# A change to a kernel

A Trainium2 kernel in raw Bass. Each change is traced through the code before it is run; then its result is given, and at the end why.

## The kernel

This version passes the check below. Parts that the changes do not touch are left out, as marked.

~~~python
import concourse.bass as bass
from concourse import mybir
from contextlib import ExitStack
F32 = mybir.dt.float32
BF16 = mybir.dt.bfloat16
I32 = mybir.dt.int32
ALU = mybir.AluOpType
ACT = mybir.ActivationFunctionType
AX = mybir.AxisListType
ds = bass.ds
P = 128
BIG = 1e30
# ... lines 13 to 16 left out
    def did(self, instruction):
        instruction.then_inc(self.sem, 1)
        self.n += 1
    def wait(self, n=None):
        self.eng.wait_ge(self.sem, self.n if n is None else n)
def build(nc, A, out):
    N = A["x"].shape[0]
    E = A["src"].shape[0]
    NB = -(-N // P)
    LAST = N - (NB - 1) * P
    ROW = 512
    Q = -(-E // ROW)
    TPR = ROW // P
    T = Q * TPR
    EP = Q * ROW
    LROW = E - (Q - 1) * ROW
    NT = A["L0_gnn_W_Q"].shape[0]
    ET = A["L0_gnn_W_edge"].shape[0]
    H = A["L1_gnn_g1_att_src"].shape[0]
    C = P // H
    H2 = 2 * H
    NW = NB * P
    NWP = NW + P
    KV = 2 * P
    SUP = 16
    GPS = SUP // TPR
    NSUP = T // SUP
    RS = NSUP // 2
    NG = -(-NB // 4)
    EPS = 1e-5
    HALF = 1536
    NGG = -(-NB // 3)
    PAIRS = T // 2
    PPS = SUP // 2
    UNIT = 2 * TPR
# ... lines 52 to 54 left out
    def dram(name, shape, dt=F32):
        return nc.dram_tensor(name, shape, dt).ap()
    kv_table = dram("kv_table", (N * ET, KV))
    v_spill = dram("v_spill", (NSUP, P, SUP * P))
    row_table = [dram(f"row_table{l}", (N, P)) for l in range(2)]
    rate_d = dram("rate_d", (2, EP))
# ... lines 61 to 67 stand in the diff
    hw_d = dram("hw_d", (P, NW))
    ctx = ExitStack()
    with ctx:
        def sb(name, shape, dt=F32):
            return ctx.enter_context(nc.sbuf_tensor(name, shape, dt))
        sems = {}
        def S(name):
            if name not in sems:
                sems[name] = ctx.enter_context(nc.semaphore(name))
            return sems[name]
        ps = ctx.enter_context(nc.psum_tensor("ps", [P, 8, 512], F32))
        def bank(i):
# ... lines 80 to 86 stand in the diff
            return node[0:Q, i * H * ROW:(i + n) * H * ROW].rearrange("p (h c) -> p h c", c=ROW)
        def cut(at, n):
            return ring[:, at:at + n]
        hTt = [cut(i * NW, NW) for i in range(NT)]
        KT = cut(NT * NW, NW)
        QT = cut((NT + 1) * NW, NWP)
        free0 = (NT + 1) * NW + NWP
        stg = [cut(free0 + i * ET * KV, ET * KV).rearrange("p (t f) -> p t f", f=KV) for i in range(2)]
        free1 = free0 + 2 * ET * KV
        eraw = ring[0:Q, free1:free1 + 6 * ROW].rearrange("p (a c) -> p a c", c=ROW)
# ... lines 97 to 116 stand in the diff
        ipw1 = weights[:, 0:KV]
        ipw2 = weights[:, KV:2 * KV].rearrange("p (a f) -> p a f", a=2)
        ipv = weights[:, 2 * KV:2 * KV + 5 * P]
        ident = sb("ident", [P, P])
        iota = sb("iota", [P, 2 * P])
# ... lines 122 to 128 left out
        contn = sb("contn", [Q, ROW], BF16)
# ... lines 130 to 133 left out
        rowf = sb("rowf", [H2, 3, Q])
        flags = sb("flags", [Q, 3, H2])
        carry = sb("carry", [H2, Q + 1])
        relT = sb("relT", [P, T])
        relbT = sb("relbT", [P, T])
        kvT = sb("kvT", [P, T], I32)
        srcT = sb("srcT", [P, T], I32)
        loT = sb("loT", [P, T], BF16)
        hiT = sb("hiT", [P, T], BF16)
        shiT = sb("shiT", [P, T], BF16)
# ... lines 144 to 150 stand in the diff
        mae = sb("mae", [P, NB, H2])
        ncol = sb("ncol", [P, NB, H2])
        nst = sb("nst", [P, NB, H2])
        al = sb("al", [P, NB, H2])
# ... lines 155 to 157 left out
        vec6 = sb("vec6", [P, 6, P])
# ... lines 159 to 165 left out
        wk2 = [wk[:, i * ROW:(i + 1) * ROW] for i in range(2)]
# ... lines 167 to 176 left out
        block = ctx.enter_context(nc.Block())
# ... lines 178 to 183 left out
        def bc(ap, axis, shape):
            return ap.unsqueeze(axis).to_broadcast(shape)
        @block.sync
        def _(sp):
            D, DP, DN, SR, TY, EW = [eraw[:, i, :] if i == 5 else eraw[:, i, :].bitcast(I32) for i in range(6)]
# ... lines 189 to 216 left out
            for l in range(2):
                sp.dma_start(starts_d[l].rearrange("(q c) h -> q (c h)", c=ROW), zero_rows).then_inc(S("zero_out"), 16)
# ... lines 219 to 225 stand in the diff
                if isinstance(b, int) and b == NB - 1:
                    sp.dma_start(kv_table[b * P * ET:N * ET, :].rearrange("(p t) f -> p t f", t=ET),
                                 stg[h][0:LAST, :, :]).then_inc(S(f"kv_out{h}"), 16)
# ... lines 229 to 239 stand in the diff
                    sp.wait_ge(S("m1"), (s - 1) * GPS)
                sp.dma_start(rateb[h], rate_d[:, ds(s * GPS * ROW, GPS * ROW)]).then_inc(S(f"rate_in{h}"), 16)
                sp.wait_ge(S(f"got{h}"), (i + 1) * 16 * SUP)
                sp.dma_start(v_spill[ds(s, 1), :, :].rearrange("a p (j f) -> p (a j) f", f=P),
                             kv_buf[h][:, :, P:KV]).then_inc(S(f"spill{h}"), 16)
                if not (first and h == 0):
                    ae_store(s - 1)
# ... lines 247 to 255 left out
            sp.wait_ge(S("ae_out"), 16 * NSUP)
            sp.wait_ge(S("sm0"), 1)
            sp.dma_start(scan_tile(0, 2), aedge_d.rearrange("h (q c) -> q h c", c=ROW)).then_inc(S("ae_in"), 16)
            for h in range(2):
                sp.wait_ge(S(f"spill{h}"), 16 * NSUP // 2)
# ... lines 261 to 267 stand in the diff
            sp.wait_ge(S("mae1"), 1)
            sp.dma_start(ends_d.rearrange("(q c) h -> q (c h)", c=ROW),
                         scan_tile(0, 2).rearrange("p h c -> p (h c)")).then_inc(S("ends_out"), 16)
# ... lines 271 to 285 left out
            for l in range(2):
# ... lines 287 to 298 left out
                def lo_in(i, h, first):
                    if not first:
                        sp.wait_ge(S("lo_oh"), 2 * i + (l * UNITS + h - 1))
                    sp.dma_start(src16[h][:, :], lo_d[:, ds((2 * i + h) * 2 * ROW, 2 * ROW)].to_broadcast([P, 2 * ROW])).then_inc(S(f"lo_in{h}"), 16)
                for h in range(2):
                    lo_in(0, h, True)
                with sp.Fori(1, UNITS // 2) as i:
                    for h in range(2):
# ... lines 307 to 320 stand in the diff
                sp.wait_ge(S("final"), g + 1)
                lo, hi = 4 * g, min(4 * g + 4, NB - 1)
                if hi > lo:
                    sp.dma_start(oa[:, lo:hi, :], nodes[0][:, lo:hi, :]).then_inc(S("out"), 16)
            sp.dma_start(ob, nodes[0][0:LAST, NB - 1, :]).then_inc(S("out"), 16)
# ... lines 326 to 328 left out
        def _(pool):
# ... lines 330 to 353 left out
            def walk1(i, h, first):
                s = 2 * i + h
                if not first:
                    pool.wait_ge(S(f"got{h}"), i * 16 * SUP)
                    pool.wait_ge(S("kT"), (s - 1) * GPS)
                    pool.wait_ge(S(f"spill{h}"), 16 * i)
                tick(2 * s)
                pool.tensor_copy(idx[:, h * SUP:(h + 1) * SUP], kvT[:, ds(s * SUP, SUP)]).then_inc(S("idx"), 1)
                pool.wait_ge(S("idx"), s + 1)
                tick(2 * s + 1)
                for j in range(SUP):
                    pool.indirect_dma_start(kv_buf[h][:, j, :], None, kv_table,
                                            bass.IndirectOffsetOnAxis(ap=idx[:, h * SUP + j:h * SUP + j + 1], axis=0)).then_inc(S(f"got{h}"), 16)
# ... lines 367 to 374 stand in the diff
            pool.wait_ge(S("ends_out"), 16)
            pool.wait_ge(S("endi"), 2)
            for b in range(NB):
                n = LAST if b == NB - 1 else P
                pool.indirect_dma_start(ncol[0:n, b, :], None, ends_d,
# ... lines 380 to 386 stand in the diff
                            pool.wait_ge(S(f"row{s}"), (2 * l + half) * 16 * SUP)
                    pool.tensor_copy(idx[:, :], srcT[:, half * RS * SUP:(half + 1) * RS * SUP]).then_inc(S("idx"), 1)
# ... lines 389 to 414 stand in the diff
                act.wait_ge(S("var"), k + 1)
                act.activation(rstd[:, :], rstd[:, :], ACT.Sqrt).then_inc(S("std"), 1)
            def turned(k, dst, scale=None, bias=None):
# ... lines 418 to 439 left out
            for i, (g, name) in enumerate((l, n) for l in (1, 2) for n in ("g{}_b", "n{}_w", "n{}_b")):
                act.dma_start(vec6[:, i, :], spread(A["L1_gnn_" + name.format(g)])).then_inc(S("w_in"), 16)
            root(0)
            turned(0, KT)
            for g in range(NG):
                n = min(512, NW - g * 512)
# ... lines 446 to 455 stand in the diff
            for h in range(2):
                kv(h, h, None)
            with act.Fori(1, (NB - 1) // 2) as i:
# ... lines 459 to 464 stand in the diff
                    f = first and gg < 2
                    act.wait_ge(S("kT"), g + 1)
                    if not f:
                        act.wait_ge(S("kq"), g - 1)
                    act.activation(kTb[gg % 2], bank(gg % 2), ACT.Copy).then_inc(S("kT_sb"), 1)
                    act.wait_ge(S("m1"), g + 1)
                    if not f:
                        act.wait_ge(S("m2"), g - 1)
                    act.activation(hid[gg % 2], bank(4), ACT.Relu, bias=tacol[:, 0:1]).then_inc(S("relu"), 1)
                    act.wait_ge(S("m2"), g + 1)
                    if not f:
                        act.wait_ge(S("m3"), g - 1)
                    act.activation(tw[gg % 2], bank(5), ACT.Tanh, bias=tacol[:, 1:2]).then_inc(S("tanh"), 1)
# ... lines 478 to 482 left out
            act.activation(scan_tile(0)[:, 0, :], scan_tile(0)[:, 0, :], ACT.Exp).then_inc(S("exp"), 1)
# ... lines 484 to 513 left out
                act.activation(scan_tile(2), scan_tile(2), ACT.Exp).then_inc(S("exp"), 1)
                act.wait_ge(S("elm"), 1 + l)
                act.activation(scan_tile(1), scan_tile(1), ACT.Exp).then_inc(S("exp"), 1)
# ... lines 517 to 522 left out
        def _(pe):
            def turn(k, came, blocks):
                for g in range(NG):
# ... lines 526 to 529 left out
                    nb = min(4, NB - 4 * g)
# ... lines 531 to 533 left out
            def carried(k, n, tile, back):
                pe.wait_ge(S("local"), k + 1)
                pe.transpose(bank(7)[0:n, 0:Q], tile[:, :, 0 if back else ROW - 1], ident[0:Q, 0:Q]).then_inc(S("carT"), 1)
                pe.wait_ge(S("carS"), k + 1)
                pe.transpose(bank(7)[0:Q, P:P + n], carry[0:n, 1:Q + 1] if back else carry[0:n, 0:Q],
                             ident[0:n, 0:n]).then_inc(S("carB"), 1)
# ... lines 540 to 542 left out
            for g in range(NG):
                pe.wait_ge(S("hTt"), NT if (g + 1) * 512 <= HALF else 2 * NT)
                if g >= 2:
                    pe.wait_ge(S("k_sb"), g - 1)
                n = min(512, NW - g * 512)
                for t in range(NT):
# ... lines 549 to 566 stand in the diff
                if b >= 2:
                    pe.wait_ge(S("kv_dve"), b - 1)
                    pe.wait_ge(S("kv_act"), b - 1)
                for half in range(2):
# ... lines 571 to 582 stand in the diff
            def walk1(i, first):
                for gg in range(2 * GPS):
                    h, g = gg // GPS, 2 * GPS * i + gg
                    if gg % GPS == 0:
                        pe.wait_ge(S(f"got{h}"), (i + 1) * 16 * SUP)
                        pe.wait_ge(S(f"rate_in{h}"), 16 * (i + 1))
                    if gg % 2 == 0:
                        _, w = nc.values_load_multi_w_load_instructions(
                            d0[0:1, ds(g * TPR, 2 * TPR)], engines=[mybir.EngineType.PE], min_val=0, max_val=NW,
                            skip_runtime_bounds_check_because="destinations are nodes")
# ... lines 593 to 608 left out
                    for j in range(TPR):
                        mm = pe.matmul(bank(2 + gg % 2)[:, j * P:(j + 1) * P], kTb[gg % 2][:, j * P:(j + 1) * P],
# ... lines 611 to 616 left out
                    pe.wait_ge(S("oh"), g + 1)
                    for j in range(TPR):
# ... lines 619 to 626 stand in the diff
            walk1(0, True)
            with pe.Fori(1, NSUP // 2) as i:
                walk1(i, False)
# ... lines 630 to 632 left out
            pe.wait_ge(S("ae"), Q)
            pe.matmul(bank(6)[:, 0:NB], tri[:, :], deg[:, :], start=True, stop=True)
# ... lines 635 to 641 stand in the diff
            carried(2, 1, scan_tile(1)[:, 0:1, :], False)
            carried(3, 1, scan_tile(2)[:, 0:1, :], True)
            pe.wait_ge(S("attn"), 1)
# ... lines 645 to 671 stand in the diff
            for g in range(-(-NB // 2)):
                if g >= 2:
                    pe.wait_ge(S("z_sb"), g - 1)
                for j in range(min(2, NB - 2 * g)):
                    b = 2 * g + j
                    mm = pe.matmul(bank(2 + g % 2)[:, j * KV:(j + 1) * KV], hT[:, b * P:(b + 1) * P], ipw1, start=True, stop=True)
# ... lines 678 to 681 left out
            for g in range(NG):
                if g >= 2:
                    pe.wait_ge(S("y_sb"), g - 1)
                for j in range(min(4, NB - 4 * g)):
                    b = 4 * g + j
                    for a in range(2):
                        mm = pe.matmul(bank(2 + g % 2)[:, j * P:(j + 1) * P], zT[a][:, b * P:(b + 1) * P], ipw2[:, a, :],
                                       start=(a == 0), stop=(a == 1))
                mm.then_inc(S("y"), 1)
            for l in range(2):
# ... lines 692 to 694 left out
                for g in range(NGG):
                    if l * NGG + g >= 2:
                        pe.wait_ge(S("hw"), l * NGG + g - 1)
                    for j in range(min(3, NB - 3 * g)):
                        b = 3 * g + j
                        mm = pe.matmul(bank(2 + (l * NGG + g) % 2)[:, j * (P + H2):(j + 1) * (P + H2)], hT[:, b * P:(b + 1) * P], Wx[:, :],
# ... lines 701 to 703 left out
                def sources(i, first):
                    for h in range(2):
# ... lines 706 to 709 left out
                        for j in range(UNIT):
                            for m in range(3):
                                mm = pe.matmul(bank(2 * h + j // TPR)[:, j % TPR * NB * H:(j % TPR + 1) * NB * H],
                                               oh16[h][:, j * P:(j + 1) * P], A3[:, m, :], start=(m == 0), stop=(m == 2))
                        mm.then_inc(S("apre"), 1)
# ... lines 715 to 739 stand in the diff
            carries = [0]
            roots = [0]
            def step(instruction):
                c.did(instruction)
                c.wait()
# ... lines 745 to 770 left out
            def running_sum(n, tile, data):
                scans(n, tile, cont[:, :], data, 0.0, SUM)
                carry_over(n, tile, pre[:, :], rowf[0:n, 0, :], 0.0, SUM, False)
# ... lines 774 to 822 left out
            def fl(t):
                return t.rearrange("p b f -> p (b f)")
# ... lines 825 to 864 left out
                    v.scalar_tensor_tensor(hTt[t][:, lo:hi], ntb[:, lo:hi], float(t), KT[:, lo:hi], ALU.is_equal, ALU.mult).then_inc(S("hTt"), 1)
            v.wait_ge(S("hTt"), 2 * NT)
            v.wait_ge(S("e_in"), 16 * N_E_IN)
            D, DP, DN, SR, TY, EW = [eraw[:, i, :] if i == 5 else eraw[:, i, :].bitcast(I32) for i in range(6)]
# ... lines 869 to 895 left out
            v.tensor_copy(ef[:, 8, 0:ROW // 2].bitcast(BF16), ef[:, 6, :]).then_inc(S("lo_ready"), 1)
            c.did(v.tensor_scalar(pen[:, :], cont[:, :], -1.0, BIG, ALU.add, ALU.mult))
            c.did(v.tensor_scalar(prepen[:, :], pre[:, :], -1.0, BIG, ALU.add, ALU.mult))
            c.wait()
# ... lines 900 to 922 stand in the diff
                    v.wait_ge(S(f"kv_out{h}"), 16 * i)
                v.tensor_copy(stg[h][:, 0:ET // 2, 0:P], bank(2 * h).rearrange("p (t f) -> p t f", f=P))
                v.tensor_copy(stg[h][:, :, P:KV], bc(bank(4 + h)[:, 0:P], 1, [P, ET, P])).then_inc(S("kv_dve"), 1)
            for h in range(2):
                kv(h, h, None)
            with v.Fori(1, (NB - 1) // 2) as i:
# ... lines 929 to 936 stand in the diff
                    if not (first and gg < 2):
                        v.wait_ge(S("hist"), g - 1)
                    v.tensor_tensor(ohh[gg % 2][:, 0:TPR, :], bc(iota16[:, 0:NB], 1, [P, TPR, NB]),
                                    bc(hiT[:, ds(g * TPR, TPR)], 2, [P, TPR, NB]), ALU.is_equal)
                    v.tensor_tensor(oh16[gg % 2][:, 0:ROW].rearrange("p (j f) -> p j f", f=P), bc(iota16[:, :], 1, [P, TPR, P]),
                                    bc(loT[:, ds(g * TPR, TPR)], 2, [P, TPR, P]), ALU.is_equal).then_inc(S("oh"), 1)
                    if not (first and gg < 1):
                        v.wait_ge(S("m3"), g)
                        if gg % GPS == 1 and not (first and gg < GPS):
                            v.wait_ge(S("ae_out"), 16 * (2 * i + gg // GPS))
                        v.tensor_copy(aeb[:, (gg - 1) % GPS * ROW:((gg - 1) % GPS + 1) * ROW], bank(6)[0:H2, :]).then_inc(S("ae"), 1)
                    v.wait_ge(S("kq"), g + 1)
# ... lines 949 to 955 stand in the diff
                walk1(i, False)
            v.wait_ge(S("m3"), Q)
            v.tensor_copy(aeb[:, (GPS - 1) * ROW:GPS * ROW], bank(6)[0:H2, :]).then_inc(S("ae"), 1)
# ... lines 959 to 964 left out
            v.tensor_scalar(endi[:, :], nb_[:, :], -1.0, None, ALU.add).then_inc(S("endi"), 1)
            v.tensor_tensor(starti[:, :], nb_[:, :], deg[:, :], ALU.subtract).then_inc(S("endi"), 1)
            X, M, Z = (scan_tile(i)[:, 0:1, :] for i in range(3))
# ... lines 968 to 973 left out
            v.wait_ge(S("exp"), 1)
            running_sum(1, M, lambda h: X[:, 0, :])
            from_ends(1, Z, lambda h: M[:, 0, :])
            step(v.tensor_scalar(Z[:, 0, :], Z[:, 0, :], 1e-10, None, ALU.add))
# ... lines 978 to 1007 stand in the diff
            step(v.tensor_scalar(nb_[:, :], deg[:, :], 1.0, None, ALU.max))
            step(v.reciprocal(nb_[:, :], nb_[:, :]))
            step(v.tensor_tensor(mae[:, :, :], ncol[:, :, :], bc(nb_[:, :], 2, [P, NB, H2]), ALU.mult))
# ... lines 1011 to 1053 left out
            for l in range(2):
# ... lines 1055 to 1075 left out
                    step(v.tensor_tensor(a3r[:, :], a3r[:, :], A3[:, m, :], ALU.subtract))
                v.tensor_copy(A3[:, 2, :], a3r[:, :]).then_inc(S("A3"), 1)
# ... lines 1078 to 1084 stand in the diff
                        if not first:
                            v.wait_ge(S("prod"), u + (l * UNITS - 1))
                        v.tensor_tensor(ohh[h][:, :, :], bc(iota16[:, 0:NB], 1, [P, UNIT, NB]),
                                        bc(shiT[:, ds(u * UNIT, UNIT)], 2, [P, UNIT, NB]), ALU.is_equal).then_inc(S("hi_oh"), 1)
# ... lines 1089 to 1104 left out
                AD, L, X, M = (scan_tile(i) for i in range(4))
# ... lines 1106 to 1118 left out
                from_ends(H, M, lambda h: AD[:, h, :])
                step(v.tensor_tensor(M, M, L, ALU.max))
# ... lines 1121 to 1161 stand in the diff
                if l == 1:
                    v.wait_ge(S("x1_in"), 16)
# ... lines 1164 to 1197 left out
~~~

## The check

Each version is built for the chip and then run in the instruction-level simulator with its race detector on. The run must end, and the outputs must be finite and agree with the reference within bounds. A version can fail by a data race, a semaphore race, a deadlock, NaN or inf, wrong values, a read of memory that it has not written, or a refusal by the build. The simulator fills memory that was never written with NaN and refuses most reads of bytes that still belong to an earlier tile.

## Change 1, to the kernel above

~~~diff
--- before.py
+++ after.py
@@ -61,7 +61,6 @@
     aedge_d = dram("aedge_d", (H2, EP))
     ends_d = dram("ends_d", (EP, H2))
     starts_d = [dram(f"starts_d{l}", (EP, H2)) for l in range(2)]
-    loops_d = [dram(f"loops_d{l}", (EP, H2)) for l in range(2)]
     lo_d = dram("lo_d", (1, EP), BF16)
     x1_d = dram("x1_d", (P, NW))
     res_d = dram("res_d", (P, NW))
@@ -80,7 +79,7 @@
             return ps[:, i, :]
         acc = ps[:, :, :].rearrange("p b c -> p (b c)")[:, 0:NWP]
         ring = sb("ring", [P, RS * SUP * P])
-        weights = sb("weights", [P, (3 * NT + ET + 4) * P])
+        weights = sb("weights", [P, max((3 * NT + ET + 4) * P, T * H2)])
         node = sb("node", [P, 3 * NW])
         nodes = [node[:, i * NW:(i + 1) * NW].rearrange("p (b f) -> p b f", f=P) for i in range(3)]
         def scan_tile(i, n=1):
@@ -97,20 +96,23 @@
         assert free1 + 6 * ROW <= RS * SUP * P
         ef = node[0:Q, 0:10 * ROW].rearrange("p (a c) -> p a c", c=ROW)
         zero_rows = node[0:Q, 10 * ROW:10 * ROW + H2 * ROW]
-        kv_buf = [cut(i * SUP * KV, SUP * KV).rearrange("p (j f) -> p j f", f=KV) for i in range(2)]
-        at = 2 * SUP * KV
+        kv_buf = [cut(i, SUP * KV).rearrange("p (j f) -> p j f", f=KV) for i in (free0, 0)]
+        at = SUP * KV
         kTb = [cut(at + i * ROW, ROW) for i in range(2)]
         hid = [cut(at + (2 + i) * ROW, ROW) for i in range(2)]
         tw = [cut(at + (4 + i) * ROW, ROW) for i in range(2)]
         assert at + 6 * ROW <= (NT + 1) * NW
-        aeb = ring[0:H2, free0:free0 + GPS * ROW]
+        aeb = ring[0:H2, free1:free1 + GPS * ROW]
         rateb = [ring[0:2, at + 6 * ROW + i * GPS * ROW:at + 6 * ROW + (i + 1) * GPS * ROW] for i in range(2)]
         assert at + 6 * ROW + 2 * GPS * ROW <= (NT + 1) * NW
         v_buf = [cut(i * SUP * P, SUP * P).rearrange("p (j f) -> p j f", f=P) for i in range(2)]
+        onehots = [cut((1 + i) * SUP * 2 * P, SUP * 2 * P) for i in range(2)]
+        assert 2 * ET * KV == SUP * KV and 3 * SUP * 2 * P <= (NT + 1) * NW
         zt = cut(0, NB * KV).rearrange("p (b f) -> p b f", f=KV)
         zT = [cut(NB * KV + i * NW, NW) for i in range(2)]
         hT = cut(NB * KV + 2 * NW, NW)
         rows = ring[:, :].rearrange("p (s j f) -> p s j f", s=RS, f=P)
+        aT = weights[:, 0:T * H2].rearrange("p (t h) -> p t h", h=H2)
         wqkv = weights[:, 0:3 * NT * P].rearrange("p (m t f) -> p m t f", m=3, t=NT)
         wedge = weights[:, 3 * NT * P:(3 * NT + ET) * P]
         tmpw = weights[:, (3 * NT + ET) * P:(3 * NT + ET + 4) * P]
@@ -144,7 +146,7 @@
         idx = sb("idx", [P, RS * SUP], I32)
         d0 = sb("d0", [1, T], I32)
         b0 = sb("b0", [1, T], I32)
-        aT = sb("aT", [P, T, H])
+        sc = sb("sc", [P, T])
         endi = sb("endi", [P, NB], I32)
         starti = sb("starti", [P, NB], I32)
         deg = sb("deg", [P, NB])
@@ -219,7 +221,7 @@
             sp.wait_ge(S("lo_ready"), 1)
             sp.dma_start(lo_d.rearrange("a (q c) -> q (a c)", c=ROW), ef[:, 8, 0:ROW // 2].bitcast(BF16)).then_inc(S("lo_out"), 16)
             sp.wait_ge(S("rate_ready"), 1)
-            sp.dma_start(rate_d.rearrange("a (q c) -> q a c", c=ROW), ef[:, 0:2, :]).then_inc(S("rate_out"), 16)
+            sp.dma_start(rate_d.rearrange("a (q c) -> q a c", c=ROW), ef[:, 0:7:6, :]).then_inc(S("rate_out"), 16)
             def kv_store(b, h):
                 sp.wait_ge(S("kv_dve"), b + 1)
                 sp.wait_ge(S("kv_act"), b + 1)
@@ -229,11 +231,13 @@
                 else:
                     sp.dma_start(kv_table[ds(b * P * ET, P * ET), :].rearrange("(p t) f -> p t f", t=ET),
                                  stg[h][:, :, :]).then_inc(S(f"kv_out{h}"), 16)
+            sp.wait_ge(S("lo_out"), 16)
             sp.wait_ge(S("rate_out"), 16)
             with sp.Fori(0, (NB - 1) // 2) as i:
                 for h in range(2):
                     kv_store(2 * i + h, h)
             kv_store(NB - 1, 0)
+            sp.wait_ge(S("q"), NG)
             def walk1(i, h, first):
                 s = 2 * i + h
                 if not first:
@@ -261,7 +265,7 @@
             def walk2(i, h, first):
                 s = 2 * i + h
                 if not first:
-                    sp.wait_ge(S("sum"), (s - 1) * PPS)
+                    sp.wait_ge(S("sum"), s - 1)
                 sp.dma_start(v_buf[h], v_spill[ds(s, 1), :, :].rearrange("a p (j f) -> p (a j) f", f=P)).then_inc(S(f"v_in{h}"), 16)
             for h in range(2):
                 walk2(0, h, True)
@@ -307,14 +311,10 @@
                         lo_in(i, h, False)
                 sp.wait_ge(S("held"), l + 1)
                 sp.dma_start(scan_tile(3), aedge_d[l * H:(l + 1) * H, :].rearrange("h (q c) -> q h c", c=ROW)).then_inc(S("ael_in"), 16)
-                sp.wait_ge(S("el"), l + 1)
-                sp.dma_start(loops_d[l].rearrange("(q c) h -> q (c h)", c=ROW),
-                             scan_tile(2, 2).rearrange("p h c -> p (h c)")).then_inc(S("loop_out"), 16)
-                sp.wait_ge(S("loop_out"), 16 * (l + 1))
-                sp.wait_ge(S("wT"), H * (l + 1))
+                sp.wait_ge(S("wT"), H2 * (l + 1))
                 sp.dma_start(nodes[0].rearrange("p b f -> p (b f)"), res_d).then_inc(S("back_in"), 16)
                 sp.dma_start(nodes[1].rearrange("p b f -> p (b f)"), hw_d).then_inc(S("back_in"), 16)
-            sp.wait_ge(S("mixed"), 2)
+            sp.wait_ge(S("x1"), 3)
             sp.dma_start(nodes[1].rearrange("p b f -> p (b f)"), x1_d).then_inc(S("x1_in"), 16)
             oa, ob = node_blocks(out)
             for g in range(NG):
@@ -367,8 +367,10 @@
             pool.wait_ge(S("kv_out0"), 16 * (NB // 2 + 1))
             pool.wait_ge(S("kv_out1"), 16 * (NB // 2))
             pool.wait_ge(S("ef_sb"), 2)
-            for h in range(2):
-                walk1(0, h, True)
+            pool.wait_ge(S("rate_ready"), 1)
+            walk1(0, 0, True)
+            pool.wait_ge(S("q"), NG)
+            walk1(0, 1, True)
             with pool.Fori(1, NSUP // 2) as i:
                 for h in range(2):
                     walk1(i, h, False)
@@ -380,7 +382,6 @@
                                         bass.IndirectOffsetOnAxis(ap=endi[0:n, b:b + 1], axis=0)).then_inc(S("sums_in"), 16)
             for l in range(2):
                 pool.wait_ge(S("row_out"), 32 * (l + 1))
-                pool.memset(al[:, :, :], 0.0).then_inc(S("al0"), 1)
                 for half in range(2):
                     if l + half > 0:
                         for s in range(RS):
@@ -389,26 +390,19 @@
                     pool.wait_ge(S("idx"), NSUP + 2 * l + half + 1)
                     for s in range(RS):
                         if half:
-                            pool.wait_ge(S("sum"), (1 + l) * PAIRS + (s + 1) * PPS)
+                            pool.wait_ge(S("sum"), NSUP + l * PAIRS + (s + 1) * PPS)
                         for j in range(SUP):
                             pool.indirect_dma_start(rows[:, s, j, :], None, row_table[l],
                                                     bass.IndirectOffsetOnAxis(ap=idx[:, s * SUP + j:s * SUP + j + 1], axis=0)).then_inc(S(f"row{s}"), 16)
-                        if s > 0:
-                            continue
-                        if half == 0:
+                        if half == 0 and s == 0:
                             pool.wait_ge(S("nst"), 2 * (l + 1))
                             pool.wait_ge(S("zero_out"), 32)
                             for b in range(NB):
                                 n = LAST if b == NB - 1 else P
                                 pool.indirect_dma_start(starts_d[l], bass.IndirectOffsetOnAxis(ap=starti[0:n, b:b + 1], axis=0),
                                                         nst[0:n, b, :], None).then_inc(S("start_out"), 16)
-                        else:
-                            pool.wait_ge(S("loop_out"), 16 * (l + 1))
-                            pool.wait_ge(S("al0"), l + 1)
-                            for b in range(NB):
-                                n = LAST if b == NB - 1 else P
-                                pool.indirect_dma_start(al[0:n, b, :], None, loops_d[l],
-                                                        bass.IndirectOffsetOnAxis(ap=endi[0:n, b:b + 1], axis=0)).then_inc(S("al_in"), 16)
+                pool.wait_ge(S("back_in"), 32 * (l + 1))
+                pool.tensor_tensor(nodes[0], nodes[0], bc(vec6[:, 3 * l, :], 1, [P, NB, P]), ALU.add).then_inc(S("mixed"), 1)
         @block.scalar
         def _(act):
             def root(k):
@@ -446,10 +440,9 @@
                 act.wait_ge(S("k"), g + 1)
                 act.activation(KT[:, g * 512:g * 512 + n], bank(6 + g % 2)[:, 0:n], ACT.Copy).then_inc(S("k_sb"), 1)
             act.wait_ge(S("rvar"), 1)
-            act.activation(ef[:, 1, :], ef[:, 1, :], ACT.Sqrt).then_inc(S("rstd0"), 1)
+            act.activation(ef[:, 6, :], ef[:, 6, :], ACT.Sqrt).then_inc(S("rstd0"), 1)
             def kv(b, h, i):
                 act.wait_ge(S("kv"), b + 1)
-                act.activation(QT[:, ds(b * P, P)], bank(6 + h)[:, 0:P], ACT.Copy).then_inc(S("q_sb"), 1)
                 if i is not None:
                     act.wait_ge(S(f"kv_out{h}"), 16 * i)
                 act.activation(stg[h][:, ET // 2:ET, 0:P], bank(2 * h + 1).rearrange("p (t f) -> p t f", f=P), ACT.Copy).then_inc(S("kv_act"), 1)
@@ -459,6 +452,10 @@
                 for h in range(2):
                     kv(2 * i + h, h, i)
             kv(NB - 1, 0, (NB - 1) // 2)
+            for g in range(NG):
+                n = min(512, NW - g * 512)
+                act.wait_ge(S("q"), g + 1)
+                act.activation(QT[:, g * 512:g * 512 + n], bank(g % 2)[:, 0:n], ACT.Copy).then_inc(S("q_sb"), 1)
             def walk1(i, first):
                 for gg in range(2 * GPS):
                     g = 2 * GPS * i + gg
@@ -549,18 +546,8 @@
                     mm = pe.matmul(bank(6 + g % 2)[:, 0:n], wqkv[:, 0, t, :], hTt[t][:, g * 512:g * 512 + n],
                                    start=(t == 0), stop=(t == NT - 1))
                 mm.then_inc(S("k"), 1)
-            pe.wait_ge(S("ef"), 1)
             pe.wait_ge(S("tr_sb"), NG)
             pe.wait_ge(S("k_sb"), NG)
-            for a, e in enumerate((4, 1, 7, 5, 2, 3, 9)):
-                for k in range(TPR):
-                    t = pe.transpose(bank(a)[:, k * Q:(k + 1) * Q], ef[:, e, k * P:(k + 1) * P], ident[0:Q, 0:Q])
-                t.then_inc(S("efT"), 1)
-            pe.wait_ge(S("flags"), 1)
-            for a in range(3):
-                t = pe.transpose(bank(7)[0:H2, a * Q:(a + 1) * Q], flags[:, a, :], ident[0:Q, 0:Q])
-            t.then_inc(S("flT"), 1)
-            pe.wait_ge(S("ef_sb"), 8)
             pe.wait_ge(S("we"), 1)
             for b in range(NB):
                 h = b % 2
@@ -571,12 +558,31 @@
                     pe.matmul(bank(2 * h + half), KT[:, b * P:(b + 1) * P], wedge[:, half * 512:(half + 1) * 512],
                               start=True, stop=True)
                 for t in range(NT):
-                    pe.matmul(bank(4 + h)[:, 0:P], hTt[t][:, b * P:(b + 1) * P], wqkv[:, 2, t, :],
-                              start=(t == 0), stop=(t == NT - 1))
-                for t in range(NT):
-                    mm = pe.matmul(bank(6 + h)[:, 0:P], wqkv[:, 1, t, :], hTt[t][:, b * P:(b + 1) * P],
+                    mm = pe.matmul(bank(4 + h)[:, 0:P], hTt[t][:, b * P:(b + 1) * P], wqkv[:, 2, t, :],
                                    start=(t == 0), stop=(t == NT - 1))
                 mm.then_inc(S("kv"), 1)
+            pe.wait_ge(S("ef"), 1)
+            pe.wait_ge(S("kv_dve"), NB)
+            pe.wait_ge(S("kv_act"), NB)
+            for a, e in enumerate((4, 1, 7, 5, 2, 3, 9)):
+                for k in range(TPR):
+                    t = pe.transpose(bank(a)[:, k * Q:(k + 1) * Q], ef[:, e, k * P:(k + 1) * P], ident[0:Q, 0:Q])
+                t.then_inc(S("efT"), 1)
+            pe.wait_ge(S("flags"), 1)
+            for a in range(3):
+                t = pe.transpose(bank(7)[0:H2, a * Q:(a + 1) * Q], flags[:, a, :], ident[0:Q, 0:Q])
+            t.then_inc(S("flT"), 1)
+            for g in range(NG):
+                pe.wait_ge(S("ef_sb"), 2)
+                if g >= 2:
+                    pe.wait_ge(S("q_sb"), g - 1)
+                n = min(512, NW - g * 512)
+                for t in range(NT):
+                    mm = pe.matmul(bank(g % 2)[:, 0:n], wqkv[:, 1, t, :], hTt[t][:, g * 512:g * 512 + n],
+                                   start=(t == 0), stop=(t == NT - 1))
+                mm.then_inc(S("q"), 1)
+            pe.wait_ge(S("ef_sb"), 8)
+            pe.wait_ge(S("q_sb"), NG)
             def edge_terms(g, gg):
                 pe.wait_ge(S("tanh"), g + 1)
                 pe.matmul(bank(6)[0:H2, :], Wm[:, :, :].rearrange("p l h -> p (l h)"), tw[gg % 2], start=True, stop=True).then_inc(S("m3"), 1)
@@ -619,8 +625,6 @@
                         mm = pe.matmul(bank(7)[:, 0:NB], oh16[gg % 2][:, j * P:(j + 1) * P], ohh[gg % 2][:, j, :],
                                        start=(first and gg == 0 and j == 0), stop=False, skip_group_check=True)
                     mm.then_inc(S("hist"), 1)
-            pe.wait_ge(S("kv_act"), NB)
-            pe.wait_ge(S("kv_dve"), NB)
             pe.wait_ge(S("d0_in"), 16)
             pe.wait_ge(S("qtpad"), 1)
             pe.wait_ge(S("Wm"), 1)
@@ -635,7 +639,7 @@
             pe.matmul(bank(6)[:, 32:32 + NB], ones[:, :], deg[:, :], start=True, stop=True).then_inc(S("cum"), 1)
             pe.wait_ge(S("score"), Q)
             for k in range(TPR):
-                t = pe.transpose(bank(0)[0:Q, k * P:(k + 1) * P], aT[:, k:T:TPR, 0], ident[:, :])
+                t = pe.transpose(bank(0)[0:Q, k * P:(k + 1) * P], sc[:, k:T:TPR], ident[:, :])
             t.then_inc(S("scT"), 1)
             carried(0, 1, scan_tile(1)[:, 0:1, :], False)
             carried(1, 1, scan_tile(2)[:, 0:1, :], True)
@@ -645,27 +649,31 @@
             for k in range(TPR):
                 t = pe.transpose(bank(0)[:, k * Q:(k + 1) * Q], scan_tile(0)[:, 0, k * P:(k + 1) * P], ident[0:Q, 0:Q])
             t.then_inc(S("wb"), 1)
+            def blocks(t):
+                return nc.values_load_multi_w_load_instructions(
+                    b0[0:1, ds(t, 8)], engines=[mybir.EngineType.PE], min_val=0, max_val=NB - 1,
+                    skip_runtime_bounds_check_because="destinations are nodes")[1]
+            def sum_tile(block, onehot, row):
+                for half in range(2):
+                    mm = pe.matmul(acc[:, ds(block * P + half * P, P)], onehot[:, half * P:(half + 1) * P], row,
+                                   start=False, stop=True, skip_group_check=True)
+                return mm
+            pe.wait_ge(S("cleared"), 1)
+            def walk2(i, h):
+                s = 2 * i + h
+                pe.wait_ge(S(f"v_in{h}"), 16 * (i + 1))
+                pe.wait_ge(S("sel"), s + 1)
+                for j in range(SUP):
+                    if j % 8 == 0:
+                        w = blocks(s * SUP + j)
+                    mm = sum_tile(w[j % 8], onehots[h][:, j * 2 * P:(j + 1) * 2 * P], v_buf[h][:, j, :])
+                mm.then_inc(S("sum"), 1)
+            walk2(0, 0)
             carried(4, H2, scan_tile(2, 2), False)
-            def block_starts(t):
-                return nc.values_load_multi_w_load_instructions(
-                    b0[0:1, ds(t, 8)], engines=[mybir.EngineType.PE], min_val=0, max_val=NW - P,
-                    skip_runtime_bounds_check_because="destinations are nodes")[1]
-            def sum_super(k, s, n0, tile):
-                for pr in range(PPS):
-                    if pr % 4 == 0:
-                        w = block_starts(s * SUP + pr * 2)
-                    pe.wait_ge(S("sel"), s * PPS + (n0 + pr + 1))
-                    for j in range(2):
-                        for half in range(2):
-                            mm = pe.matmul(acc[:, ds(w[pr % 4 * 2 + j] + half * P, P)],
-                                           wk2[pr % 2][:, (j * 2 + half) * P:(j * 2 + half + 1) * P], tile(pr * 2 + j),
-                                           start=False, stop=True, skip_group_check=True)
-                    mm.then_inc(S("sum"), 1)
-            pe.wait_ge(S("cleared"), 1)
-            with pe.Fori(0, NSUP // 2) as i:
+            walk2(0, 1)
+            with pe.Fori(1, NSUP // 2) as i:
                 for h in range(2):
-                    pe.wait_ge(S(f"v_in{h}"), 16 * (i + 1))
-                    sum_super(0, 2 * i + h, 0, lambda j: v_buf[h][:, j, :])
+                    walk2(i, h)
             turn(1, NG, lambda b: nodes[1][:, b, :])
             pe.wait_ge(S("tr_sb"), 2 * NG)
             pe.wait_ge(S("ip_in"), 16 * 6)
@@ -715,25 +723,40 @@
                 sources(0, True)
                 with pe.Fori(1, UNITS // 2) as i:
                     sources(i, False)
-                carried(5 + 4 * l, H2, scan_tile(0, 2), False)
+                carried(5 + 3 * l, H2, scan_tile(0, 2), False)
                 pe.wait_ge(S("asel"), (l + 1) * UNITS)
                 for h in range(H):
                     for k in range(TPR):
                         t = pe.transpose(bank(h)[0:Q, k * P:(k + 1) * P], aT[:, k:T:TPR, h], ident[:, :])
                     t.then_inc(S("xT"), 1)
-                carried(6 + 4 * l, H, scan_tile(0), False)
-                carried(7 + 4 * l, H, scan_tile(3), True)
-                pe.wait_ge(S("exp"), 2 + 2 * l)
-                for h in range(H):
-                    for k in range(TPR):
-                        t = pe.transpose(bank(h)[:, k * Q:(k + 1) * Q], scan_tile(2)[:, h, k * P:(k + 1) * P], ident[0:Q, 0:Q])
-                    t.then_inc(S("wb"), 1)
-                carried(8 + 4 * l, H, scan_tile(0), False)
+                carried(6 + 3 * l, H, scan_tile(0), False)
+                carried(7 + 3 * l, H, scan_tile(3), True)
+                for a, tile in enumerate((2, 1)):
+                    if a == 0:
+                        pe.wait_ge(S("exp"), 2 + 2 * l)
+                    else:
+                        pe.wait_ge(S("el"), l + 1)
+                    for h in range(H):
+                        for k in range(TPR):
+                            t = pe.transpose(bank(a * H + h)[:, k * Q:(k + 1) * Q], scan_tile(tile)[:, h, k * P:(k + 1) * P], ident[0:Q, 0:Q])
+                        t.then_inc(S("wb"), 1)
                 pe.wait_ge(S("cleared"), l + 2)
                 with pe.Fori(0, 2) as half:
                     for s in range(RS):
                         pe.wait_ge(S("msg"), half * RS + (l * NSUP + s + 1))
-                        sum_super(1 + l, half * RS + s, (1 + l) * PAIRS, lambda j: rows[:, s, j, :])
+                        for pr in range(PPS):
+                            n = (half * RS + s) * PPS + pr
+                            if pr % 4 == 0:
+                                w = blocks(half * (RS * SUP) + (s * SUP + pr * 2))
+                            pe.wait_ge(S("sel"), n + (NSUP + l * PAIRS + 1))
+                            for j in range(2):
+                                b_, onehot = w[pr % 4 * 2 + j], wk2[pr % 2][:, j * 2 * P:(j + 1) * 2 * P]
+                                sum_tile(b_, onehot, rows[:, s, pr * 2 + j, :])
+                                for k in range(2):
+                                    mm = pe.matmul(bank(7)[:, ds(b_ * H2 + k * H2, H2)], onehot[:, k * P:(k + 1) * P],
+                                                   aT[:, ds(half * (RS * SUP) + (s * SUP + pr * 2 + j), 1), :].rearrange("p a h -> p (a h)"),
+                                                   start=False, stop=True, skip_group_check=True)
+                            mm.then_inc(S("sum"), 1)
         @block.vector
         def _(v):
             c = Chain(v, S("dve"))
@@ -900,23 +923,14 @@
             c.did(v.tensor_copy(flags[:, 0, :], pre[:, ROW - 1:ROW].to_broadcast([Q, H2])))
             c.did(v.tensor_copy(flags[:, 1, :], prepen[:, ROW - 1:ROW].to_broadcast([Q, H2])))
             v.tensor_copy(flags[:, 2, :], post[:, 0:1].to_broadcast([Q, H2])).then_inc(S("flags"), 1)
-            for a, t in enumerate((kvT, srcT, relT, loT, hiT, shiT, relbT)):
-                v.wait_ge(S("efT"), a + 1)
-                v.tensor_copy(t[:, :].rearrange("p (q k) -> p k q", k=TPR), bank(a)[:, 0:T].rearrange("p (k q) -> p k q", k=TPR)).then_inc(S("ef_sb"), 1)
-            v.wait_ge(S("d0_in"), 16)
-            v.tensor_scalar(b0[:, :], d0[:, :], 7, 7, ALU.arith_shift_right, ALU.arith_shift_left).then_inc(S("b0"), 1)
-            v.wait_ge(S("flT"), 1)
-            v.tensor_copy(rowf[:, :, :], bank(7)[0:H2, 0:3 * Q].rearrange("p (a q) -> p a q", a=3)).then_inc(S("ef_sb"), 1)
             va, cab, vb = (smal[0:Q, i:i + 1] for i in (2, 3, 4))
-            v.wait_ge(S("lo_out"), 16)
-            v.wait_ge(S("efT"), 7)
-            step(v.tensor_scalar(ef[:, 1, :], EW, va, cab, ALU.mult, ALU.add))
-            step(v.tensor_tensor(ef[:, 1, :], ef[:, 1, :], EW, ALU.mult))
-            step(v.tensor_scalar(ef[:, 1, :], ef[:, 1, :], vb, 0.0, ALU.add, ALU.max))
-            v.tensor_scalar(ef[:, 1, :], ef[:, 1, :], EPS, None, ALU.add).then_inc(S("rvar"), 1)
+            step(v.tensor_scalar(ef[:, 6, :], EW, va, cab, ALU.mult, ALU.add))
+            step(v.tensor_tensor(ef[:, 6, :], ef[:, 6, :], EW, ALU.mult))
+            step(v.tensor_scalar(ef[:, 6, :], ef[:, 6, :], vb, 0.0, ALU.add, ALU.max))
+            v.tensor_scalar(ef[:, 6, :], ef[:, 6, :], EPS, None, ALU.add).then_inc(S("rvar"), 1)
             v.wait_ge(S("rstd0"), 1)
-            step(v.reciprocal(ef[:, 1, :], ef[:, 1, :]))
-            v.tensor_tensor(ef[:, 0, :], ef[:, 1, :], EW, ALU.mult).then_inc(S("rate_ready"), 1)
+            step(v.reciprocal(ef[:, 6, :], ef[:, 6, :]))
+            v.tensor_tensor(ef[:, 0, :], ef[:, 6, :], EW, ALU.mult).then_inc(S("rate_ready"), 1)
             def kv(b, h, i):
                 v.wait_ge(S("kv"), b + 1)
                 if i is not None:
@@ -929,8 +943,14 @@
                 for h in range(2):
                     kv(2 * i + h, h, i)
             kv(NB - 1, 0, (NB - 1) // 2)
-            v.wait_ge(S("kv_out0"), 16 * (NB // 2 + 1))
-            v.wait_ge(S("kv_out1"), 16 * (NB // 2))
+            for a, t in enumerate((kvT, srcT, relT, loT, hiT, shiT, relbT)):
+                v.wait_ge(S("efT"), a + 1)
+                v.tensor_copy(t[:, :].rearrange("p (q k) -> p k q", k=TPR), bank(a)[:, 0:T].rearrange("p (k q) -> p k q", k=TPR)).then_inc(S("ef_sb"), 1)
+            v.wait_ge(S("d0_in"), 16)
+            v.tensor_scalar(b0[:, :], d0[:, :], 7, None, ALU.arith_shift_right).then_inc(S("b0"), 1)
+            v.wait_ge(S("flT"), 1)
+            v.tensor_copy(rowf[:, :, :], bank(7)[0:H2, 0:3 * Q].rearrange("p (a q) -> p a q", a=3)).then_inc(S("ef_sb"), 1)
+            v.wait_ge(S("ef_sb"), 8)
             def walk1(i, first):
                 for gg in range(2 * GPS):
                     g = 2 * GPS * i + gg
@@ -949,7 +969,7 @@
                     for j in range(TPR):
                         G = bank(2 + gg % 2)[:, j * P:(j + 1) * P]
                         s = v.scalar_tensor_tensor(G, iota[:, 0:P], relT[:, ds(g * TPR + j, 1)], G, ALU.is_equal, ALU.mult,
-                                                   accum_out=aT[:, ds(g * TPR + j, 1), 0])
+                                                   accum_out=sc[:, ds(g * TPR + j, 1)])
                     s.then_inc(S("score"), 1)
             walk1(0, True)
             with v.Fori(1, NSUP // 2) as i:
@@ -978,30 +998,29 @@
             step(v.reciprocal(Z[:, 0, :], Z[:, 0, :]))
             v.tensor_tensor(X[:, 0, :], X[:, 0, :], Z[:, 0, :], ALU.mult).then_inc(S("attn"), 1)
             v.wait_ge(S("wb"), 1)
-            v.tensor_copy(aT[:, :, 0].rearrange("p (q k) -> p k q", k=TPR), bank(0)[:, 0:T].rearrange("p (k q) -> p k q", k=TPR)).then_inc(S("sm0"), 1)
+            v.tensor_copy(sc[:, :].rearrange("p (q k) -> p k q", k=TPR), bank(0)[:, 0:T].rearrange("p (k q) -> p k q", k=TPR)).then_inc(S("sm0"), 1)
+            v.wait_ge(S("sm0"), 1)
+            v.memset(ps[:, :, :], 0.0).then_inc(S("cleared"), 1)
+            def walk2(i, h, first):
+                s = 2 * i + h
+                if not first:
+                    v.wait_ge(S("sum"), s - 1)
+                for j in range(SUP):
+                    t = s * SUP + j
+                    o = v.tensor_scalar(onehots[h][:, j * 2 * P:(j + 1) * 2 * P], iota[:, :], relbT[:, ds(t, 1)],
+                                        sc[:, ds(t, 1)], ALU.is_equal, ALU.mult)
+                o.then_inc(S("sel"), 1)
+            for h in range(2):
+                walk2(0, h, True)
             v.wait_ge(S("ae_in"), 16)
             running_sum(H2, scan_tile(2, 2), lambda h: scan_tile(0, 2)[:, h, :])
             v.tensor_copy(scan_tile(0, 2).rearrange("p h c -> p (h c)").rearrange("p (c h) -> p h c", h=H2),
                           scan_tile(2, 2)).then_inc(S("mae1"), 1)
-            v.wait_ge(S("sm0"), 1)
-            v.memset(acc, 0.0).then_inc(S("cleared"), 1)
-            def selections(s, n0, first, weighted):
-                for pr in range(PPS):
-                    if not (first and pr < 2):
-                        v.wait_ge(S("sum"), s * PPS + (n0 + pr - 1))
-                    for j in range(2):
-                        t = s * SUP + (pr * 2 + j)
-                        o = wk2[pr % 2][:, j * 2 * P:(j + 1) * 2 * P]
-                        if weighted:
-                            i = v.tensor_scalar(o, iota[:, :], relbT[:, ds(t, 1)], aT[:, ds(t, 1), 0], ALU.is_equal, ALU.mult)
-                        else:
-                            i = v.tensor_scalar(o, iota[:, :], relbT[:, ds(t, 1)], None, ALU.is_equal)
-                    i.then_inc(S("sel"), 1)
-            selections(0, 0, True, True)
-            with v.Fori(1, NSUP) as s:
-                selections(s, 0, False, True)
+            with v.Fori(1, NSUP // 2) as i:
+                for h in range(2):
+                    walk2(i, h, False)
             v.wait_ge(S("x_in"), 64)
-            v.wait_ge(S("sum"), PAIRS)
+            v.wait_ge(S("sum"), NSUP)
             v.tensor_tensor(fl(nodes[0]), fl(nodes[0]), acc[:, 0:NW], ALU.add).then_inc(S("x1"), 1)
             v.wait_ge(S("x1"), 1)
             v.wait_ge(S("sums_in"), 16 * NB)
@@ -1078,7 +1097,7 @@
                 def select(u, h):
                     v.wait_ge(S("prod"), u + (l * UNITS + 1))
                     prod = wk[:, 0:UNIT * NB * H].rearrange("p (j b h) -> p j h b", b=NB, h=H)
-                    v.tensor_reduce(aT[:, ds(u * UNIT, UNIT), :], prod, AX.X, ALU.add).then_inc(S("asel"), 1)
+                    v.tensor_reduce(aT[:, ds(u * UNIT, UNIT), 0:H], prod, AX.X, ALU.add).then_inc(S("asel"), 1)
                 def sources(i, first):
                     for h in range(2):
                         u = 2 * i + h
@@ -1121,41 +1140,43 @@
                 v.tensor_tensor(X, X, M, ALU.subtract).then_inc(S("xm"), 1)
                 v.tensor_tensor(L, L, M, ALU.subtract).then_inc(S("elm"), 1)
                 v.wait_ge(S("exp"), 2 + 2 * l)
-                running_sum(H, AD, lambda h: X[:, h, :])
+                v.wait_ge(S("exp"), 3 + 2 * l)
                 for h in range(H):
-                    v.wait_ge(S("wb"), 1 + l * H + h + 1)
+                    i = v.scalar_tensor_tensor(L[:, h, :], contn[:, :], 1.0, L[:, h, :], ALU.is_lt, ALU.mult)
+                    if h < H - 1:
+                        c.did(i)
+                i.then_inc(S("el"), 1)
+                for h in range(H2):
+                    v.wait_ge(S("wb"), 1 + l * H2 + h + 1)
                     v.tensor_copy(aT[:, :, h].rearrange("p (q k) -> p k q", k=TPR),
                                   bank(h)[:, 0:T].rearrange("p (k q) -> p k q", k=TPR)).then_inc(S("wT"), 1)
-                v.wait_ge(S("wT"), H * (l + 1))
-                v.memset(acc, 0.0).then_inc(S("cleared"), 1)
-                v.wait_ge(S("exp"), 3 + 2 * l)
-                ends = scan_tile(2, 2).rearrange("p h c -> p (h c)").rearrange("p (c h) -> p h c", h=H2)
-                c.did(v.tensor_copy(ends[:, 0:H, :], AD))
-                v.tensor_copy(ends[:, H:H2, :], L).then_inc(S("el"), 1)
+                v.wait_ge(S("wT"), H2 * (l + 1))
+                v.memset(ps[:, :, :], 0.0).then_inc(S("cleared"), 1)
                 with v.Fori(0, 2) as half:
                     for s in range(RS):
                         v.wait_ge(S(f"row{s}"), (half + 2 * l + 1) * 16 * SUP)
                         r = rows[:, s, :, :].rearrange("p j (h c) -> p j h c", c=C)
-                        v.tensor_tensor(r, r, bc(aT[:, ds(half * (RS * SUP) + s * SUP, SUP), :], 3, [P, SUP, H, C]), ALU.mult).then_inc(S("msg"), 1)
-                        selections(half * RS + s, (1 + l) * PAIRS, False, False)
-                bias, nw, nb = (vec6[:, 3 * l + i, :] for i in range(3))
+                        v.tensor_tensor(r, r, bc(aT[:, ds(half * (RS * SUP) + s * SUP, SUP), 0:H], 3, [P, SUP, H, C]), ALU.mult).then_inc(S("msg"), 1)
+                        for pr in range(PPS):
+                            v.wait_ge(S("sum"), (half * RS + s) * PPS + (NSUP + l * PAIRS + pr - 1))
+                            for j in range(2):
+                                i = v.tensor_scalar(wk2[pr % 2][:, j * 2 * P:(j + 1) * 2 * P], iota[:, :],
+                                                    relbT[:, ds(half * (RS * SUP) + (s * SUP + pr * 2 + j), 1)], None, ALU.is_equal)
+                            i.then_inc(S("sel"), 1)
+                nw, nb = (vec6[:, 3 * l + i, :] for i in (1, 2))
                 v.wait_ge(S("back_in"), 32 * (l + 1))
-                v.wait_ge(S("al0"), l + 1)
-                v.wait_ge(S("al_in"), 16 * NB * (l + 1))
+                v.wait_ge(S("sum"), NSUP + (1 + l) * PAIRS)
+                step(v.tensor_copy(al[:, :, :], bank(7)[:, 0:NB * H2].rearrange("p (b h) -> p b h", h=H2)))
                 share, loop = al[:, :, 0:H], al[:, :, H:H2]
+                r, m = fl(nodes[1]).rearrange("p (b h c) -> p b h c", h=H, c=C), fl(nodes[1])
+                c.did(v.tensor_tensor(r, r, bc(loop, 3, [P, NB, H, C]), ALU.mult))
                 step(v.tensor_tensor(share, share, loop, ALU.add))
                 step(v.tensor_scalar(share, share, 1e-16, None, ALU.add))
                 step(v.reciprocal(share, share))
-                step(v.tensor_tensor(loop, loop, share, ALU.mult))
-                r = fl(nodes[1]).rearrange("p (b h c) -> p b h c", h=H, c=C)
-                step(v.tensor_tensor(r, r, bc(loop, 3, [P, NB, H, C]), ALU.mult))
-                step(v.tensor_tensor(nodes[1], nodes[1], bc(bias, 1, [P, NB, P]), ALU.add))
-                v.tensor_tensor(nodes[0], nodes[0], nodes[1], ALU.add).then_inc(S("mixed"), 1)
+                step(v.tensor_tensor(m, m, acc[:, 0:NW], ALU.add))
+                step(v.tensor_tensor(r, r, bc(share, 3, [P, NB, H, C]), ALU.mult))
                 v.wait_ge(S("mixed"), l + 1)
-                v.wait_ge(S("sum"), (2 + l) * PAIRS)
-                step(v.tensor_tensor(fl(nodes[2]).rearrange("p (b h c) -> p b h c", h=H, c=C),
-                                     acc[:, 0:NW].rearrange("p (b h c) -> p b h c", h=H, c=C), bc(share, 3, [P, NB, H, C]), ALU.mult))
-                v.tensor_tensor(nodes[0], nodes[0], nodes[2], ALU.add).then_inc(S("x1"), 1)
+                v.tensor_tensor(nodes[0], nodes[0], nodes[1], ALU.add).then_inc(S("x1"), 1)
                 v.wait_ge(S("x1"), 2 + l)
                 step(v.tensor_scalar(fl(nodes[0]), fl(nodes[0]), -10.0, 10.0, ALU.max, ALU.min))
                 moments(nodes[0])
~~~

### Trace

1. Hunks in order.
 - `loops_d` goes. `weights` grows to `max(..., T * H2)`, and `aT` becomes a view of it with H2 columns.
 - `kv_buf` moves to `free0` and 0, `at` to 4096, `aeb` to `free1`; `onehots` covers ring 4096..12288.
 - `sc` is new.
 - The rate terms move from `ef[:,1]` to `ef[:,6]`, and `rate_d` is read from `0:7:6`.
 - SP waits change: `lo_out`, `q`, `sum`, `wT`, `x1`.
 - Pool loses the `al` gather and gains a bias add with `mixed`.
 - Q projection becomes its own pass (`q`, `q_sb`, banks 0/1), and the `ef` transposes move after the kv loop.
 - `b0` becomes a block index.
 - walk2 signals once per super-tile.
 - Layers lose one carried sum and gain `wb`/`wT` for H2 planes; bank 7 collects sums of `aT`.

2. Sizes. The assertion `2 * ET * KV == SUP * KV` means ET=8. `kv_buf[0]` is then exactly the two `stg` buffers, ending at `free1`. For H=4 and T=512, as an example, `weights` needs 4096 floats. The old `aT` of 2048 floats goes and `sc` adds 512, so in total there is no growth.

3. Does gathering into `kv_buf[0]` hit `stg`? Pool waits `kv_out0` to 16*(NB//2+1) and `kv_out1` to 16*(NB//2) first. `kv_buf[1]` covers hTt, and Pool waits `q` at NG before `walk1(0, 1, True)`. PE issued the K and kv matmuls before those, and matmuls complete in order. SP also waits `q` before filling `rateb`. ScalarE writes `kTb` only after `kT`, which PE issues behind the q pass. All are ordered.

4. `aeb` now lies on `eraw`. The last printed reader of `EW` is VectorE's multiply for `ef[:, 0, :]`, before walk1 on the same strict FIFO, with many waits between. The old waits on `kv_out*` protected `stg`, which `aeb` no longer touches.

5. Does the rate change spoil a transpose? The transposed planes are 4,1,7,5,2,3,9; plane 6 is absent. Its earlier reader is the copy into plane 8, ahead of the write and with `c.wait()` between. `0:7:6` selects planes 0 and 6, rate then rstd, the old row order. Removing VectorE's `lo_out` wait is covered because SP waits it before kv stores, and VectorE's third kv trip waits `kv_out0` at 16.

6. Is there a startup cycle? VectorE reaches `rvar` without PE's kv matmuls or `ef` transposes. ScalarE finishes `k_sb`, takes `rvar`, gives `rstd0`. VectorE gives `rate_ready` and enters kv. PE runs kv, then waits `kv_dve` and `kv_act` at NB, transposes into banks 0 to 6, then 7. VectorE copies them. PE waits `ef_sb` 2 before using banks 0/1, so their readers are done. For g=2 it waits `q_sb` 1, for g=3 `q_sb` 2: two buffers are guarded. `ef_sb` 8 is reached by seven copies and `rowf`. No cycle appears.

7. walk2. VectorE clears `ps`, fills `onehots[0]` and `[1]`, giving `sel` 2. PE consumes s=0, performs `carried(4,...)`, then s=1. At s=2 VectorE and SP wait `sum` 1, meaning s=0 is done; at s=3, 2; the last trip waits NSUP-2. Each buffer's earlier reader is finished. SP issues `ae_in` and both first v loads before waiting `mae1`, so the running sum can progress. `onehots` overlays `kTb`, `hid`, `tw`, `rateb`, whose readers precede `m3` at Q. `zt` comes after `sum` NSUP.

8. Can `carried(4)` damage the open sums? It writes bank 7. `acc` spans NW+P columns, so it stays out of bank 7 when NB is at most 27. The actual N is not printed. The `ef` plus `zero_rows` layout, 18*512 at H=4, needs NB of at least 24, and the kv loop needs an odd NB; 25 gives 3328 columns, below 3584. VectorE reads of bank 7 then meet PE only in other banks. The assumption is plausible but not provable here.

9. Bits. PSUM is zeroed and the sums use `start=False`. The Trainium skill, on PSUM, says accumulation onto a VectorE zero and an overwrite give the same answer when the seed is 0. Carried transposes into bank 7 precede the clear in each layer. Column (NB-1)*8+8+8 stays inside 512.

10. Layer counts. `carried` uses 5,6,7 then 8,9,10; the removed `running_sum(H, AD...)` was the fourth. `wb` starts at 1 and adds H2 per layer: waits 2..9, then 10..17 for H=4. Banks a*H+h are 0..7, matching `bank(h)`. Bank 7's earlier carry values were read before `el`. `el` rides on the last masking op; VectorE is FIFO, so the earlier planes are finished.

11. Sum loop. At n=0 VectorE waits `sum` NSUP-1; at n=2, NSUP+1, so n=0 is consumed. The last n is PAIRS-1, giving NSUP+PAIRS, which the tail waits for. Pool's half 1 waits NSUP+l*PAIRS+(s+1)*PPS, freeing row s. `blocks` uses the same tile index as `relbT`. The old start was block*128, and the new one multiplies by P afterwards.

12. Who owns `weights` when `aT` is written? The in-projection weights end at column 2*KV+5*P. `zT`/`y` work finishes before the layer sources. The load gates for these weights and for `Wx` are left out. The q pass reads `wqkv` later than before, so an early ip load gated on `kv` would collide; no printed line shows one.

13. Values. The old gather took the segment sum of X and the last L. The new sum of X is equal, and `contn < 1` keeps L only where the next edge differs. The result (hw*loop + acc)/(sum+loop+1e-16) plus bias equals the old expression. Both `al` rows for padding nodes are zero from the clear, so the reciprocal is of 1e-16 and finite.

14. Pool's bias add is SBUF only, waits `back_in`, and VectorE waits `mixed` before the final add. `back_in` follows `wT` at H2*(l+1), when all scan tiles are read. `vec6` loading is ordered only through a left-out `w_in` wait. SP overwrites `nodes[1]` after `x1` 3, the add that reads it; VectorE then takes `x1_in`.

15. No printed line yields a failure. The riskiest new access is the PE use of bank 7 beside `acc`, closed by the `cleared` wait and the column count for the likely NB. The hidden weight-load gate remains the second risk. The forecast is a pass.

Verdict before the run: it passes the check (chance of passing: 77 in 100).

### Result

The version passed the check.

## Why change 1 passed

A near version failed with a data race:

~~~text
RaceCondition: Single-core race (core 0)
READ(hiT) without proper synchronization with prior op WRITE(hiT) which is DVE instruction #211, but this READ is only synchronized with DVE instructions through #206.
Prior Instruction I-25037 : DVE TensorCopy wait:S[efT]>=5 out=[dt.bfloat16@hiT_set:[[416, 128], [1, 4], [4, 104]]] in=[dt.float32@ps_set+2048:[[4096, 128], [1, 416]]]  update:S[ef_sb]++1
Current Instruction I-25048 : DVE TensorTensor wait:S[kv_out1]>=192 out=[dt.bfloat16@ohh0_set:[[200, 128], [1, 100]]] in=[dt.bfloat16@iota16_set:[[128, 128], [0, 4], [1, 25]], dt.bfloat16@hiT_set:[[416, 128], [1, 4], [0, 25]]] op=AluOpType.is_equal 
~~~

From that version to this one:

~~~diff
--- before.py
+++ after.py
@@ -232,4 +232,5 @@
                     sp.dma_start(kv_table[ds(b * P * ET, P * ET), :].rearrange("(p t) f -> p t f", t=ET),
                                  stg[h][:, :, :]).then_inc(S(f"kv_out{h}"), 16)
+            sp.wait_ge(S("lo_out"), 16)
             sp.wait_ge(S("rate_out"), 16)
             with sp.Fori(0, (NB - 1) // 2) as i:
@@ -950,6 +951,5 @@
             v.wait_ge(S("flT"), 1)
             v.tensor_copy(rowf[:, :, :], bank(7)[0:H2, 0:3 * Q].rearrange("p (a q) -> p a q", a=3)).then_inc(S("ef_sb"), 1)
-            v.wait_ge(S("kv_out0"), 16 * (NB // 2 + 1))
-            v.wait_ge(S("kv_out1"), 16 * (NB // 2))
+            v.wait_ge(S("ef_sb"), 8)
             def walk1(i, first):
                 for gg in range(2 * GPS):
~~~

The easiest break is the move of the seven `ef_sb` copies to a point after the kv loop. VectorE writes `hiT` there and reads it back at the start of `walk1`.

Between them the near version had waits on `efT`, `d0_in` and `flT`, then those on `kv_out0` and `kv_out1`, but none on `ef_sb`. The two `kv_out` semaphores follow the kv stores, which wait on `kv_dve`, so they prove VectorE work only up to the last kv copy. The message says this: the read is synchronized through #206, while the fifth copy, waiting `S[efT]>=5` and writing `hiT`, is #211. The printed `kv_out1>=192` is 16 * (NB // 2) with NB = 25.

Before the change the same waits sufficed, because the copies preceded the kv loop and their completion was implied by later `kv_dve` increments on the in-order engine.

Here `v.wait_ge(S("ef_sb"), 8)` replaces them. Seven tile copies and the `rowf` copy make exactly eight increments, so all are complete before `walk1`.

The rule is the checker's, shown in the message: VectorE's program order does not cover its own read after write. The Trainium skill on VectorE agrees that a semaphore is wanted, but also measured that one intervening op removes the stale read. `shiT`, `relbT`, `b0` and `rowf` writes intervene here, so harm on a chip is not run and unclear.

The trace in hindsight. The forecast was right, but the trace never tested the access that decides this case. Step 6 counted `ef_sb` 8 as "seven copies and `rowf`", which is correct, and used it only for progress and PE's banks. It did not ask what orders VectorE's reads of `hiT` and `loT` after its own writes.

The message's shapes give T = 416 and NB = 25. That settles step 8's assumption: `acc` ends at 26 * 128 = 3328, below 3584 where bank 7 starts.

Steps 12 and 14 rested on left-out gates for `weights` and `vec6`, and step 13 on the left-out definition of `contn`. The pass settles those doubts for the simulator only.

To carry over. When a block of VectorE writes moves past a loop, recheck what each later wait proves: a wait that covered the writes through the loop's increments may now stop short of them, so the reader needs a wait that reaches them (here `ef_sb` at 8) or, on VectorE itself, an explicit drain.
